# A change to a kernel

A Trainium2 kernel in raw Bass. Each change is traced through the code before it is run; then its result is given, and at the end why.

## The inputs

The reference program's inputs, by name, type and shape:

~~~text
x: float32 [6250, 128]
src: int32 [100000]
dst: int32 [100000]
edge_attr_16: float32 [100000, 16]
edge_attr_64: float32 [100000, 64]
edge_type_4: int32 [100000]
L0_gnn_eps: float32 []
L0_gnn_W1: float32 [128, 128]
L0_gnn_b1: float32 [128]
L0_gnn_gamma1: float32 [128]
L0_gnn_beta1: float32 [128]
L0_gnn_a1: float32 []
L0_gnn_W2: float32 [128, 128]
L0_gnn_b2: float32 [128]
L0_gnn_gamma2: float32 [128]
L0_gnn_beta2: float32 [128]
L0_gnn_a2: float32 []
L1_gnn_W_node: float32 [128, 128]
L1_gnn_b_node: float32 [128]
L1_gnn_W_edge: float32 [64, 128]
L1_gnn_b_edge: float32 [128]
L1_gnn_lyr_We: float32 [2, 128, 128]
L1_gnn_lyr_be: float32 [2, 128]
L1_gnn_lyr_W: float32 [2, 128, 128]
L1_gnn_att_src: float32 [2, 128]
L1_gnn_att_dst: float32 [2, 128]
L1_gnn_lyr_bias: float32 [2, 128]
L2_gnn_rel_emb: float32 [4, 8]
L2_gnn_W_l: float32 [4, 128, 512]
L2_gnn_b_l: float32 [4, 512]
L2_gnn_W_r: float32 [4, 128, 512]
L2_gnn_b_r: float32 [4, 512]
L2_gnn_W_e: float32 [4, 24, 512]
L2_gnn_att: float32 [4, 4, 128]
L2_gnn_bias: float32 [4, 128]
L2_gnn_gate: float32 [4]
L2_gnn_g1: float32 [128]
L2_gnn_bt1: float32 [128]
L2_gnn_g2: float32 [128]
L2_gnn_bt2: float32 [128]
L2_gnn_Wf1: float32 [128, 256]
L2_gnn_bf1: float32 [256]
L2_gnn_Wf2: float32 [256, 128]
L2_gnn_bf2: float32 [128]
L3_gnn_W: float32 [128, 128]
L3_gnn_b: float32 [128]
~~~

## The kernel

This version passes the check below. Parts that the changes do not touch are left out, as marked.

~~~python
from contextlib import ExitStack
import numpy as np
import concourse.bass as bass
import concourse.mybir as mybir
F32 = mybir.dt.float32
I32 = mybir.dt.int32
BF16 = mybir.dt.bfloat16
ALU = mybir.AluOpType
ACT = mybir.ActivationFunctionType
AX_X = mybir.AxisListType.X
ENG = mybir.EngineType
P = 128
# ... lines 13 to 21 left out
IT = P * G
# ... lines 23 to 25 left out
R, H, HC, DE, DR = 4, 4, 512, 16, 8
TROW = F + 2
ROW = F + 2
LROW = HC + H
# ... lines 30 to 38 left out
CHN = H * R
SPAN, FRONT, RUN = 32, 16, 4
NRUN, WIDE = SPAN // RUN, RUN * P
SCHUNKS = -(-(TILES + FRONT) // SPAN)
SGROUPS = -(-SCHUNKS // 4)
CST = 4 * SGROUPS
# ... lines 45 to 56 left out
    def up(self, by=1):
        self.n += by
        return self.h, by
    def at(self, count, by=1):
        return self.h, self.base + count * by
    def now(self):
        return self.h, self.n
# ... lines 64 to 92 left out
def make_constants(k):
# ... lines 94 to 101 left out
    with k.nc.Block() as block:
        @block.gpsimd
        def _(e):
# ... lines 105 to 115 left out
            e.iota(tmp[:, P + 1:2 * P + 1], pattern=[[0, H], [1, R], [0, NRUN]], base=0, channel_multiplier=0
# ... lines 117 to 132 left out
    for bank, (lo, hi) in zip(banks, HALVES):
# ... lines 134 to 138 left out
    for h, (bank, (lo, hi)) in enumerate(zip(banks, HALVES)):
# ... lines 140 to 142 left out
class Plan:
# ... lines 144 to 167 left out
    def begin(self):
        (self.dve, self.counted, self.summed, self.passing, self.spread, self.rowed, self.taued, self.turned,
         self.indexed, self.recs_in, self.keyed, self.edged, self.ended, self.joined, self.cast, self.stored
# ... lines 171 to 181 left out
    def sync(self, e):
        e.wait_ge(*self.cast.at(1))
        e.dma_start(self.local_rows[:, :].rearrange("(p g) q -> p (g q)", g=G), self.local16[:, :]
                    ).then_inc(*self.stored.up(16))
        e.wait_ge(*self.stored.at(1, 16))
# ... lines 187 to 299 left out
        for lo, hi, bank in ((0, 4, 0), (4, G, 1)):
# ... lines 301 to 336 left out
    for g, (lo, hi) in enumerate(GROUPS):
# ... lines 338 to 345 left out
    for g, (lo, hi) in enumerate(GROUPS):
# ... lines 347 to 350 left out
    for g, (lo, hi) in enumerate(GROUPS):
# ... lines 352 to 355 left out
    for g, (lo, hi) in enumerate(GROUPS):
# ... lines 357 to 364 left out
    for g, (lo, hi) in enumerate(GROUPS):
# ... lines 366 to 373 left out
    for lo, hi in QUARTERS:
        e.tensor_tensor(x3[:, lo:hi, :], x3[:, lo:hi, :], over(stat[:, lo:hi], F), ALU.subtract
                        ).then_inc(*centred.up())
    for j, (lo, hi) in enumerate(QUARTERS):
# ... lines 378 to 391 left out
    for j, (lo, hi) in enumerate(QUARTERS):
# ... lines 393 to 397 left out
def gather_rows(e, table, idx, rows, width, got, consumed):
    ring = len(rows)
    for i in range(PAIRS):
# ... lines 401 to 403 left out
        to = rows[j % ring]
        w = to.shape[1] // PAIR
        e.indirect_dma_start(
            to[:, n * w:n * w + width], None, table[:, :],
# ... lines 408 to 503 left out
        lo, hi = self.blocks(q)
# ... lines 505 to 515 left out
        lo, hi = self.blocks(q)
# ... lines 517 to 519 left out
        lo, hi = self.blocks(q)
# ... lines 521 to 666 left out
def gat_nodes(k, c, w, layer, x, gx, node, d_parts, bias, table):
    name = f"gat{layer}"
    g3, xw = blocks3(gx, GROW), GROW if layer else F
    with ExitStack() as pre:
# ... lines 671 to 682 left out
        dve, wn_turned, widened, folded, whole_in, stored = k.begin(
            "dve", "turned_in", "widened", "folded", "weighed", "stored")
        with k.nc.Block() as block:
            @block.sync
            def _(e):
                for dst, src in loads:
                    e.dma_start(dst, src).then_inc(*loaded.up(16))
                for j, (lo, hi) in enumerate(THREES):
                    e.wait_ge(*taken.at(j + 1))
                    e.dma_start(tv[lo:hi].rearrange("b p f -> p b f"), g3[:, lo:hi, 0:TROW]).then_inc(*stored.up(16))
                e.wait_ge(*stored.at(len(THREES), 16))
# ... lines 694 to 751 left out
def gat_edges(k, c, ed, name, acc, table, local_rows, d_parts, shift=None):
    with ExitStack() as mid:
# ... lines 754 to 764 left out
        span, met, rest = sb("span", 2 * CT, rows=1), sb("met", CT + 1, rows=1), sb("rest", CT + 1, rows=1)
# ... lines 766 to 781 left out
        with k.nc.Block() as block:
# ... lines 783 to 799 left out
            def _(e):
                for cn in range(CHUNKS):
# ... lines 802 to 818 left out
                    for to, col in ((row_f, fwd[:, P - 1:P]), (row_b, bwd[:, 0:1]), (row_w, whole[:, :])):
                        m = e.matmul(to, col, c["ident"][0:CT, 0:CT], start=True, stop=True)
# ... lines 821 to 1047 left out
def rel_tables(k, c, ed, w, x, acc, tabs, t, soft):
    left, right, attr_rows, type_rows = tabs[0:4]
    attr_in, score, edge_w, attp, gate = w["attr"], t["score"], t["edge_w"], t["attp"], t["gate"]
    with ExitStack() as pre:
# ... lines 1052 to 1058 left out
        att_f, att_parts = score[:, 0:2 * HC], sb("att_parts", 3 * HC, BF16, R)
        att_of_row = score[:, 2 * HC:3 * HC]
        w32, w_rest = score[:, 3 * HC:3 * HC + LROW], score[:, 3 * HC + LROW:3 * HC + 2 * LROW]
        attr32 = score[:, 3 * HC + 2 * LROW:3 * HC + 2 * LROW + EC]
        rel, wrel, att_all = sb("rel_emb", R, F32, DR), sb("rel_we", R * HC, F32, DR), sb("att_all", R * HC)
        w_lin, b_lin = ([sb(f"{n}{j}", R * H) for j in range(2)] for n in ("w_lin", "b_lin"))
# ... lines 1065 to 1095 left out
        stored = k.slots("row_out", 2)
        with k.nc.Block() as block:
            @block.sync
            def _(e):
# ... lines 1100 to 1105 left out
                for side, (wn, bn, tab) in enumerate(sides):
                    tview = tab[:, :].rearrange("(b p r) f -> b p (r f)", p=P, r=R)
                    for b in range(NB):
# ... lines 1109 to 1116 left out
                        e.dma_start(tview[b], out_rows[n % 2][:, :]).then_inc(*stored[n % 2].up(16))
                e.wait_ge(*packed.at(3, 16))
                for j in range(2):
                    e.wait_ge(*stored[j].at(NB, 16))
# ... lines 1121 to 1127 left out
            def _(e):
# ... lines 1129 to 1131 left out
                for n in range(2 * NB):
# ... lines 1133 to 1154 left out
                    e.matmul(k.psum[5 + n % 2][:, 0:R * H], cols[:, b * P:(b + 1) * P], w_lin[side][:, :], start=True,
                             stop=True).then_inc(*lin_product.up())
            @block.scalar
            def _(e):
# ... lines 1159 to 1163 left out
                store = lambda row, j, n: e.dma_start(row.rearrange("(p j) -> p j", j=n), part(j, n))
                for n in range(1 + R):
                    j = 0 if n == 0 else 1 + (n - 1) % 2
                    e.wait_ge(*typed.at(n + 1))
                    store(type_rows[n], j, SLOTS).then_inc(*part_out[j].up(16))
                e.wait_ge(*typed.at(1 + R))
                for f in range(DE):
# ... lines 1171 to 1180 left out
                    for n, j in enumerate((0, 1, 2, 0)):
                        store(attr_rows[n * DE + f], j, EC).then_inc(*part_out[j].up(16))
# ... lines 1183 to 1186 left out
            def _(e):
# ... lines 1188 to 1190 left out
                def gates():
# ... lines 1192 to 1197 left out
                    e.tensor_scalar(gq(8 + R, R), gq(8, R), 1.0 / H, None, ALU.mult).then_inc(*dve.up())
# ... lines 1199 to 1203 left out
                def between(n):
# ... lines 1205 to 1226 left out
                    for r in range(R):
# ... lines 1228 to 1231 left out
                        if n in (FOLD(r) + 2, FOLD(r) + 3):
# ... lines 1233 to 1236 left out
                            e.tensor_reduce(dst[:, r * H:(r + 1) * H], scratch[:, :].rearrange("p (h c) -> p h c", c=F),
# ... lines 1238 to 1248 left out
                for n in range(2 * NB):
# ... lines 1250 to 1254 left out
                    if n >= 2:
                        e.wait_ge(*stored[n % 2].at(n // 2, 16))
# ... lines 1257 to 1262 left out
                    e.tensor_tensor(ob[:, :].rearrange("p (r f) -> p r f", f=LROW)[:, :, HC:LROW],
                                    k.psum[5 + n % 2][:, 0:R * H].rearrange("p (r h) -> p r h", h=H),
                                    b_lin[side][:, :].rearrange("p (r h) -> p r h", h=H), ALU.add
                                    ).then_inc(*lin_biased.up())
class Softmax:
    def __init__(self, k, c, t, own):
        self.k, self.c, self.t = k, c, t
        sb = lambda n, w, dt=F32, rows=P: k.sb("soft_" + n, w, dt, rows, own)
        self.same, self.step = sb("same", WIDE + 1), sb("step", WIDE + 1)
        self.near01, self.near, self.far = sb("near01", WIDE), sb("near", WIDE), sb("far", WIDE)
        self.pen, self.val, self.top, self.tot, self.ex = (sb(n, WIDE) for n in ("pen", "val", "top", "tot", "ex"))
        self.carry, self.tiny = sb("carry", 1), sb("tiny", 1)
        self.code, self.pick = sb("code", SGROUPS * WIDE, BF16), sb("pick", WIDE)
        self.parts = sb("parts", 4 * P)
        self.heads, self.by_type = sb("heads", 16), sb("by_type", H * R)
        self.ratio, self.ratios = sb("ratio", SGROUPS * R), sb("ratios", SGROUPS * R * 16)
# ... lines 1279 to 1288 left out
    def place(self, k, own):
        sb = lambda n, w, dt=F32: k.sb("soft_" + n, w, dt, P, own)
        spare = lambda g: self.t["score"][:, g * WIDE:(g + 1) * WIDE].bitcast(I32)
        self.key_i, self.key_g, self.typ_g = spare(SGROUPS - 1), spare(SGROUPS - 3), spare(SGROUPS - 2)
        self.typ_i = sb("typ_i", WIDE, I32)[:, :]
        self.key = self.other = self.pick
        self.last_i = sb("last_i", SGROUPS, I32)
        self.straight_w = sb("straight_w", 3 * NRUN * P, BF16)
        self.score, self.lin = ([sb(f"{n}{j}", P) for j in range(2)] for n in ("score", "lin"))
# ... lines 1298 to 1313 left out
    def prepare_vector(self, e, edge_w, gate):
        c, dve, r9 = self.c, self.dve, self.rows9
        for t in (self.same, self.straight_w, self.parts, self.zcarry, self.first_m, self.last_m, self.first_z,
                  self.last_z, *self.score, *self.lin):
            e.memset(t[:, :], 0.0).then_inc(*dve.up())
        e.memset(self.t["score"][:, (SGROUPS - 1) * WIDE:SGROUPS * WIDE], 0.0).then_inc(*dve.up())
# ... lines 1320 to 1325 left out
        e.tensor_reduce(self.heads[:, :], c["ident"][:, :].rearrange("p (a u) -> p a u", u=NRUN), AX_X, ALU.add
# ... lines 1327 to 1329 left out
        e.tensor_reduce(self.pick[:, 0:H * NRUN].rearrange("p (h u) -> p h u", u=NRUN),
                        c["ident"][:, :].rearrange("p (h r u) -> p h u r", r=R, u=NRUN), AX_X, ALU.add
# ... lines 1332 to 1338 left out
        for u in range(NRUN):
            to = self.straight_w[:, :].rearrange("p (q v h r w) -> p q v h r w", q=3, v=NRUN, h=H, r=R)[:, :, u]
            for q in range(3):
                e.tensor_copy(to[:, q, :, :, u], over(tails[:, q, :], R)).then_inc(*dve.up())
# ... lines 1343 to 1352 left out
    def sync_keys(self, e, cn, keys, types):
# ... lines 1354 to 1357 left out
        for to, src in ((self.key_i, keys), (self.typ_i, types)):
            rows = src[cn * SPAN:(cn + 1) * SPAN, :].rearrange("(u j) q -> u (j q)", j=RUN)
            e.dma_start(to, rows.unsqueeze(0).to_broadcast([CHN, NRUN, WIDE])).then_inc(*self.keys_in.up(16))
    def sync_codes(self, e, g, keys, types):
        if g:
            e.wait_ge(*self.coded.at(g))
        for n in range(4):
            for to, src in ((self.key_g, keys), (self.typ_g, types)):
                rows = src[(4 * g + n) * SPAN:(4 * g + n + 1) * SPAN, :].rearrange("(u j) q -> u (j q)", j=RUN)
                e.dma_start(to[n * 32:(n + 1) * 32, :], rows.unsqueeze(0).to_broadcast([H, NRUN, WIDE])
                            ).then_inc(*self.codes_in.up(16))
    def flags_vector(self, e, cn, n):
# ... lines 1370 to 1376 left out
        if n == 23:
            e.wait_ge(*self.copied.at(2 * (cn + 1)))
            e.tensor_tensor(self.same[:, 1:WIDE], self.key[:, 1:WIDE], self.key[:, 0:WIDE - 1], ALU.is_equal
                            ).then_inc(*dve.up())
            e.wait_ge(*dve.now())
            e.tensor_scalar(self.step[:, 1:WIDE], self.same[:, 1:WIDE], -1.0, BIG, ALU.add, ALU.mult
# ... lines 1383 to 1387 left out
        if n == 25:
            e.tensor_scalar(self.far[:, :], self.key[:, :], self.key[:, WIDE - 1:WIDE], -BIG, ALU.not_equal, ALU.mult
# ... lines 1390 to 1419 left out
        if n == 29 and cn % 2 == 0 and 0 < cn <= 2 * SGROUPS:
# ... lines 1421 to 1423 left out
            e.tensor_tensor(self.other[:, :], self.key_g, self.last_i[:, g:g + 1].to_broadcast([P, WIDE]),
                            ALU.not_equal).then_inc(*dve.up())
            e.wait_ge(*dve.now())
            e.scalar_tensor_tensor(out=self.code[:, g * WIDE:(g + 1) * WIDE], in0=self.other[:, :], scalar=9.0,
                                   in1=self.typ_g, op0=ALU.mult, op1=ALU.add).then_inc(*self.coded.up())
    def flags_tensor(self, e, cn, n):
        if n == 26:
# ... lines 1431 to 1435 left out
            e.matmul(small[0:1, 2 * P:3 * P], self.key[:, WIDE - 1:WIDE], ident[:, :], start=True, stop=True
                     ).then_inc(*self.keys_rowed.up())
    def straight_tensor(self, e, cn, u, feats, feat_in, W):
        first = cn * SPAN - FRONT + u * RUN
        if first < 0 or first >= TILES:
            return
        j, at, wide = first // BATCH, first % BATCH * P, min(RUN, TILES - first) * P
# ... lines 1443 to 1447 left out
        for q, half in enumerate((0, 0, 1)):
            m = e.matmul(self.k.psum[BANK_V][:, 0:wide], self.straight_w[:, (q * NRUN + u) * P:(q * NRUN + u + 1) * P],
# ... lines 1450 to 1452 left out
    def straight_of(self, cn, n):
        by = self.lin[cn % 2][:, :].rearrange("p (j h u) -> p j h u", h=H, u=NRUN)
        return by[:, n % RUN:n % RUN + PAIR, :, n // RUN]
    def chunk_tensor(self, e, cn, n):
        k, c, small = self.k, self.c, self.k.psum[BANK_S]
        if n == 1:
            e.wait_ge(*self.chunk_scored.at(R * (cn + 1)))
            for j in range(RUN):
                m = e.matmul(k.psum[BANK_V][:, j * P:(j + 1) * P], self.top[:, j * P:(j + 1) * P], c["ident"][:, :],
                             start=False, stop=(j == RUN - 1))
            m.then_inc(*self.turned.up())
        for at, end in ((3, self.top[:, WIDE - 1:WIDE]), (7, self.tot[:, 0:1]), (13, self.top[:, WIDE - 1:WIDE]),
# ... lines 1465 to 1472 left out
        if n == 24:
            e.wait_ge(*self.weighed.at(cn + 1))
            e.matmul(small[:, 0:WIDE], self.parts[:, cn % 4 * P:(cn % 4 + 1) * P], self.ex[:, :], start=True, stop=True
                     ).then_inc(*self.grouped.up())
    def chunk_scalar(self, e, cn, n):
# ... lines 1478 to 1491 left out
        if n == 25:
            e.wait_ge(*self.grouped.at(cn + 1))
            part, at = slice(cn % 4 * 32, (cn % 4 + 1) * 32), cn // 4 * WIDE
            e.copy(self.t["score"][part, at:at + WIDE], self.k.psum[BANK_S][part, 0:WIDE]).then_inc(*self.group_out.up())
    def chunk_vector(self, e, cn, n):
# ... lines 1497 to 1512 left out
        if n == 0:
            lin, sc = self.lin[cn % 2], self.score[cn % 2]
# ... lines 1515 to 1517 left out
            by_type = self.top[:, :].rearrange("p (a r u) -> p a r u", r=R, u=NRUN)
            for r in range(R):
                e.tensor_copy(by_type[:, :, r], sc[:, :].rearrange("p (a u) -> p a u", u=NRUN)
                              ).then_inc(*self.chunk_scored.up())
        if n == 2:
# ... lines 1523 to 1528 left out
            e.tensor_tensor_scan(self.top[:, :], self.step[:, 0:WIDE], self.val[:, :], -BIG, ALU.add, ALU.max
# ... lines 1530 to 1537 left out
        if n == 6:
            merge(self.near, self.top, ALU.add, ALU.max, dve)
            e.tensor_tensor_scan(back(self.tot, 0, WIDE), back(self.step, 1, WIDE + 1), back(self.top, 0, WIDE), -BIG,
# ... lines 1541 to 1557 left out
        if n == 12:
            e.wait_ge(*self.exped.at(cn + 1))
            e.tensor_tensor_scan(self.top[:, :], self.same[:, 0:WIDE], self.ex[:, :], 0.0, ALU.mult, ALU.add
# ... lines 1561 to 1572 left out
        if n == 16:
            merge(self.near01, self.top, ALU.mult, ALU.add, dve)
            e.tensor_tensor_scan(back(self.tot, 0, WIDE), back(self.step, 1, WIDE + 1), back(self.top, 0, WIDE), -BIG,
# ... lines 1576 to 1601 left out
    def mend_vector(self, e):
# ... lines 1603 to 1617 left out
        by = self.k.psum[BANK_S][:, 0:n].rearrange("p (h r g c) -> p r g c h", h=H, r=R, c=4)
        out = self.ratios[:, :].rearrange("p (r g c h) -> p r g c h", r=R, c=4, h=H)
        heads = self.heads[:, :].rearrange("p (c h) -> p c h", h=H)
        for r in range(R):
            for g in range(SGROUPS):
# ... lines 1623 to 1626 left out
    def mend_group_vector(self, e, g, done):
        part, code = self.t["score"][:, g * WIDE:(g + 1) * WIDE], self.code[:, g * WIDE:(g + 1) * WIDE]
        e.wait_ge(*self.group_out.at(min(4 * (g + 1), SCHUNKS)))
        for r in range(R):
            e.wait_ge(*self.dve.now())
            e.tensor_scalar(self.pick[:, :], code, float(r), self.ratio[:, r * SGROUPS + g:r * SGROUPS + g + 1],
# ... lines 1633 to 1636 left out
def rel_scores(k, c, ed, w, tabs, t, acc, soft):
    left, right, attr_rows, type_rows = tabs[0:4]
    edge_w, attp, gate = t["edge_w"], t["attp"], t["gate"]
    with ExitStack() as mid:
# ... lines 1641 to 1661 left out
        with k.nc.Block() as block:
            @block.gpsimd
            def _(e):
                for i in range(TILES):
                    j, n = divmod(i, PAIR)
                    for tab, idx, to, got, used in ((right, ed["idx_r"], rights, right_in, edge_made),
# ... lines 1668 to 1671 left out
                        e.indirect_dma_start(
                            to[j % NG][:, n * LROW:(n + 1) * LROW], None, tab[:, :],
                            bass.IndirectOffsetOnAxis(ap=idx[:, i:i + 1], axis=0)).then_inc(*got[j % NG].up(16))
            @block.sync
            def _(e):
                for j in range(-(-TILES // BATCH)):
# ... lines 1678 to 1682 left out
                    if j % 8 == 4 and j // 8 < SGROUPS:
                        soft.sync_codes(e, j // 8, w["keys"], w["types"])
                    if j >= NF:
                        e.wait_ge(*edge_made.at((j - NF + 1) * BATCH))
                        e.wait_ge(*soft.straightened.at((j - NF + 1) * BATCH // RUN))
# ... lines 1688 to 1695 left out
            def _(e):
                for i in range(TILES):
# ... lines 1698 to 1709 left out
                    if i >= NE:
                        e.wait_ge(*scored.at(i - NE + 1))
                    e.matmul(k.psum[bank_a[i % NE]][:, 0:HC], types[j % NF][0:3 * R, n * P:(n + 1) * P], attp[:, :],
                             start=True, stop=True).then_inc(*soft.att_made.up())
                    cn, n = place(i)
                    if n % RUN == 1 and n > 1:
                        soft.straight_tensor(e, cn, n // RUN - 1, feats, feat_in, W)
                    if n == 1 and cn:
                        soft.straight_tensor(e, cn - 1, NRUN - 1, feats, feat_in, W)
                    if cn:
                        soft.chunk_tensor(e, cn - 1, n)
                    soft.flags_tensor(e, cn, n)
                cn, n = place(TILES - 1)
                for u in range((n - 1) // RUN, NRUN):
                    soft.straight_tensor(e, cn, u, feats, feat_in, W)
            @block.scalar
            def _(e):
                for i in range(TILES):
                    e.wait_ge(*summed.at(i + 1))
                    if i >= NA:
                        e.wait_ge(*scored.at(i - NA + 1))
                    e.activation(positive[i % NA][:, :], side(lefts, i), ACT.Relu, scale=0.8).then_inc(*relued.up())
                    cn, n = place(i)
                    if cn:
                        soft.chunk_scalar(e, cn - 1, n)
            @block.vector
            def _(e):
                def mask(j):
                    e.wait_ge(*feat_in[j % NF].at(3 * (j // NF + 1), 16))
                    both = feats[j % NF][:, :].rearrange("p (a q) -> p a q", q=W)
                    e.tensor_tensor(both, both, types[j % NF][:, :].unsqueeze(1).to_broadcast([P, 2, W]), ALU.mult
                                    ).then_inc(*masked.up())
                for i in range(TILES + AHEAD):
                    cn, n = place(i)
                    if i < TILES:
                        if i == 0:
                            mask(0)
                            soft.prepare_vector(e, edge_w, gate)
                        if i % BATCH == 0 and i + BATCH < TILES:
                            mask(i // BATCH + 1)
                        j, xs = i // PAIR, side(lefts, i)
                        if i % PAIR == 0:
                            e.wait_ge(*left_in[j % NG].at(PAIR * (j // NG + 1), 16))
                            e.wait_ge(*right_in[j % NG].at(PAIR * (j // NG + 1), 16))
                            e.tensor_tensor(soft.straight_of(cn, n), tail(lefts, j), tail(rights, j), ALU.add
                                            ).then_inc(*lin_added.up())
                        e.wait_ge(*edge_made.at(i + 1))
                        e.tensor_tensor(xs, xs, k.psum[bank_x[i % NX]][:, 0:HC], ALU.add).then_inc(*summed.up())
                        if cn and n:
                            soft.chunk_vector(e, cn - 1, n)
                        soft.flags_vector(e, cn, n)
                    if i >= AHEAD:
                        at = i - AHEAD
                        pos, (cs, ns) = positive[at % NA], place(at)
                        e.wait_ge(*relued.at(at + 1))
                        e.wait_ge(*soft.att_made.at(at + 1))
                        for h in range(H):
                            s = slice(h * F, (h + 1) * F)
                            col = ns % RUN * 32 + h * NRUN + ns // RUN
                            d = e.tensor_tensor_reduce(out=pos[:, s], in0=pos[:, s], in1=k.psum[bank_a[at % NE]][:, s],
                                                       scale=1.0, scalar=0.0, op0=ALU.mult, op1=ALU.add,
                                                       accum_out=soft.score[cs % 2][:, col:col + 1])
                        d.then_inc(*scored.up())
                    if i < TILES and cn and n == 0:
                        soft.chunk_vector(e, cn - 1, 0)
                soft.chunk_vector(e, SCHUNKS - 1, 0)
def rel_sum(k, c, ed, left, pair_w, soft, t, acc):
    with ExitStack() as late:
        NG, NS, NBANK, FIX, FETCH, TURN = 15, 3, 5, 24, 72, 100
        rows = [k.sb(f"msg{j}", PAIR * LROW, ctx=late) for j in range(NG)]
        hot = [k.sb(f"rhot{j}", PAIR * P, ctx=late) for j in range(NS)]
        hotw = [(soft.val, soft.top), (soft.ex, soft.same), (soft.step, soft.pen)]
        by_pair, weight = [soft.near, soft.far], [soft.near01, soft.tot]
        got = k.slots("pool_dma", NG)
        weights_in, stored = k.slots("pool_dma_w", 2), k.slots("w_stored", 2)
        filled, hot_made, scaled_v, scaled_s, product, added, fixed, turned, placed = k.begin(
            "filled", "hot_made", "scaled_v", "scaled_s", "product", "added", "fixed", "turned", "placed")
        (brow_made,) = k.begin("biased")
        LAST, NBATCH = SCHUNKS - 1, PAIRS // PAIR
        (chained,) = k.begin("dve")
# ... lines 1790 to 1795 stand in the diff
                def fetch(g):
                    e.wait_ge(*stored[g % 2].at(16 * (g // 2 + 1), 16))
                    if g >= 2:
                        e.wait_ge(*turned.at(g - 1))
                    e.indirect_dma_start(
                        by_pair[g % 2][:, :], None, pair_w[0:(g + 1) * P, :],
                        bass.IndirectOffsetOnAxis(ap=ed["weight_row"][:, g:g + 1], axis=0)).then_inc(*weights_in[g % 2].up(16))
                for i in range(PAIRS):
                    j, n = divmod(i, PAIR)
                    if i == NG * PAIR:
                        fetch(0)
                    g, where = part_of(i)
                    if where == FETCH and g + 1 < G:
                        fetch(g + 1)
                    if n == 0 and j >= NG:
                        e.wait_ge(*product.at(j - NG + 1))
                    e.indirect_dma_start(
                        rows[j % NG][:, n * LROW:(n + 1) * LROW], None, left[:, :],
                        bass.IndirectOffsetOnAxis(ap=ed["pidx"][:, i:i + 1], axis=0)).then_inc(*got[j % NG].up(16))
            @block.sync
            def _(e):
                for g in range(SGROUPS):
# ... lines 1818 to 1830 stand in the diff
            def _(e):
                def put(g):
                    e.wait_ge(*turned.at(g + 1))
                    e.copy(weight[g % 2][:, :], k.psum[BANK_T][:, 0:WIDE]).then_inc(*placed.up())
                e.wait_ge(*brow_made.at(R))
                e.copy(blocks3(acc, ROW)[:, :, 0:F], brow.unsqueeze(1).to_broadcast([P, NB, F])).then_inc(*filled.up())
                for n in range(SPAN):
                    soft.chunk_scalar(e, LAST, n)
# ... lines 1839 to 1844 stand in the diff
                    if where == 0 or j == 0:
                        e.wait_ge(*placed.at(g + 1))
                    if where == TURN + 2 and g + 1 < G:
                        put(g + 1)
                    e.wait_ge(*hot_made.at(j + 1))
                    if j >= NS:
                        e.wait_ge(*product.at(j - NS + 1))
                    for n in range(PAIR):
                        for h in (2, 3):
                            m = e.mul(hotw[j % NS][n][:, h * P:(h + 1) * P], hot[j % NS][:, n * P:(n + 1) * P],
                                      weight_of(j * PAIR + n, h))
                    m.then_inc(*scaled_s.up())
            @block.tensor
            def _(e):
                def turn(g):
                    e.wait_ge(*weights_in[g % 2].at(g // 2 + 1, 16))
                    if g:
                        e.wait_ge(*placed.at(g))
                    for h in range(H):
                        m = e.transpose(k.psum[BANK_T][:, h * P:(h + 1) * P], by_pair[g % 2][:, h * P:(h + 1) * P],
                                        c["ident"][:, :])
                    m.then_inc(*turned.up())
                for n in range(SPAN):
                    soft.chunk_tensor(e, LAST, n)
                soft.mend_tensor(e)
                e.wait_ge(*soft.valued.at(SCHUNKS))
                turn(0)
                for j in range(NBATCH):
                    g, where = part_of(j * PAIR)
                    if where == TURN and g + 1 < G:
                        turn(g + 1)
                    e.wait_ge(*got[j % NG].at(PAIR * (j // NG + 1), 16))
                    if j >= NBANK:
                        e.wait_ge(*added.at(j - NBANK + 1))
                    e.wait_ge(*scaled_v.at(j + 1))
                    e.wait_ge(*scaled_s.at(j + 1))
                    for n in range(PAIR):
                        for h in range(H):
                            m = e.matmul(k.psum[j % NBANK][:, n * F:(n + 1) * F], hotw[j % NS][n][:, h * P:(h + 1) * P],
                                         rows[j % NG][:, n * LROW + h * F:n * LROW + (h + 1) * F], start=(h == 0),
                                         stop=(h == H - 1))
                    m.then_inc(*product.up())
            @block.vector
            def _(e):
                e.tensor_scalar(brow, brow, gate[:, 8:9], None, ALU.mult).then_inc(*brow_made.up())
                for r in range(1, R):
                    e.wait_ge(*brow_made.now())
                    e.scalar_tensor_tensor(out=brow, in0=t["b_row"][:, r * F:(r + 1) * F], scalar=gate[:, 8 + r:9 + r],
                                           in1=brow, op0=ALU.mult, op1=ALU.add).then_inc(*brow_made.up())
                for n in range(1, SPAN):
                    soft.chunk_vector(e, LAST, n)
                soft.mend_vector(e)
                soft.mend_group_vector(e, 0, fixed)
                for i in range(NBATCH + 2):
                    if i < NBATCH:
                        g, where = part_of(i * PAIR)
                        if where == 0 or i == 0:
                            e.wait_ge(*placed.at(g + 1))
                        if where == FIX and g + 1 < SGROUPS:
                            soft.mend_group_vector(e, g + 1, fixed)
                        if i >= NS:
                            e.wait_ge(*scaled_s.at(i - NS + 1))
                            e.wait_ge(*product.at(i - NS + 1))
                        mine = ed["local"][:, i * PAIR:(i + 1) * PAIR]
                        for n in range(PAIR):
                            m = e.tensor_scalar(hot[i % NS][:, n * P:(n + 1) * P], c["node_iota"][:, :], mine[:, n:n + 1], None,
                                                ALU.is_equal)
                        m.then_inc(*hot_made.up())
                        for n in range(PAIR):
                            for h in range(2):
                                m = e.tensor_scalar(hotw[i % NS][n][:, h * P:(h + 1) * P], c["node_iota"][:, :],
                                                    mine[:, n:n + 1], weight_of(i * PAIR + n, h), ALU.is_equal, ALU.mult)
                        m.then_inc(*scaled_v.up())
                    b = i - 2
                    if b >= 0:
                        if b * PAIR % BATCH == 0:
                            at = k.regs(ENG.DVE, ed["acc_row"], b * PAIR, BATCH, (NB - 1) * ROW)
                        e.wait_ge(*product.at(b + 1))
                        for n in range(PAIR):
                            into = acc[:, bass.ds(at[(b * PAIR + n) % BATCH], F)]
# ... lines 1925 to 1927 left out
def ffn_and_nodes(k, c, ed, w, x, acc, h, dinv, bias, table):
    with ExitStack() as own:
# ... lines 1930 to 1938 left out
        u_row, gain, after = row(0), row(2), row(3)
# ... lines 1940 to 1955 left out
        product, silued, second, taken, mapped, stored = k.begin(
            "product", "silued", "second", "taken", "rowed", "stored")
        at_norm = lambda turn, g: normed.at(turn * NB + GROUPS[g][1])
        with k.nc.Block() as block:
            @block.sync
            def _(e):
# ... lines 1962 to 1964 left out
                for g, (lo, hi) in enumerate(GROUPS):
                    e.wait_ge(*mapped.at(g + 1))
                    e.dma_start(tv[lo:hi].rearrange("b p f -> p b f"), h3[:, lo:hi, :]).then_inc(*stored.up(16))
                e.wait_ge(*stored.at(ng, 16))
# ... lines 1969 to 1980 left out
            def _(e):
# ... lines 1982 to 1998 left out
                def outer(g):
# ... lines 2000 to 2003 left out
                    for b in range(lo, hi):
                        to, at = k.psum[4 + g % 2][:, (b - lo) * P:(b - lo + 1) * P], (b - lo) * P
                        e.matmul(to, cols[:, b * P:(b + 1) * P], diag[:, :], start=True, stop=False)
                        e.matmul(to, z[:, at:at + P], wf2[:, 0:F], start=False, stop=False)
                        m = e.matmul(to, z[:, 4 * P + at:5 * P + at], wf2[:, F:D2], start=False, stop=True)
# ... lines 2009 to 2148 left out
def relational_layer(k, c, ed, w, x, acc, tabs):
    with ExitStack() as own:
        t = {"score": k.sb("score", IT * H, ctx=own), "gate": k.sb("gate", 8 + 4 * R, ctx=own),
# ... lines 2152 to 2160 left out
class Ending:
    def __init__(self, k, x, acc, h, dinv, bias, out, own):
# ... lines 2163 to 2165 left out
        self.relued, self.mixed, self.stored = k.begin("relued", "mixed", "stored")
# ... lines 2167 to 2194 left out
    def sync(self, e):
        for g, (lo, hi) in enumerate(GROUPS):
            e.wait_ge(*self.norm.normed(g))
            if hi < NB:
                e.dma_start(self.out[lo * P:hi * P, :].rearrange("(b p) f -> p b f", p=P),
                            blocks3(self.val)[:, lo:hi, :]).then_inc(*self.stored.up(16))
            else:
                e.dma_start(self.out[lo * P:N, :], self.val[0:LAST, lo * P:NP]).then_inc(*self.stored.up(16))
        e.wait_ge(*self.stored.at(len(GROUPS), 16))
# ... lines 2204 to 2210 left out
def build(nc, w, out, tables):
    with ExitStack() as ctx:
# ... lines 2213 to 2226 left out
        relational_layer(k, c, ed, w, x, acc, (tables["left"], tables["right"], tables["attr_rows"],
                                               tables["type_rows"], tables["pair_w"]))
# ... lines 2229 to 2235 left out
def kernel(**inputs):
# ... lines 2237 to 2245 left out
    arrays["last_keys"] = keys[SPAN - 1::SPAN, P - 1].reshape(SGROUPS, 4).T
# ... lines 2247 to 2256 left out
    tables = {
        "gat": nc.dram_tensor("gat_table", (NP, TROW), F32, kind="Internal").ap(),
        "gcn": nc.dram_tensor("gcn_table", (NP, F), F32, kind="Internal").ap(),
        "left": nc.dram_tensor("left_table", (NP * R, LROW), F32, kind="Internal").ap(),
        "right": nc.dram_tensor("right_table", (NP * R, LROW), F32, kind="Internal").ap(),
        "attr_rows": nc.dram_tensor("attr_rows", (4 * DE, EP), BF16, kind="Internal").ap(),
        "type_rows": nc.dram_tensor("type_rows", (1 + R, P * SLOTS), BF16, kind="Internal").ap(),
        "pair_w": nc.dram_tensor("pair_w", (IT, H * P), F32, kind="Internal").ap(),
        "local_rows": nc.dram_tensor("local_rows", (IT, P), BF16, kind="Internal").ap(),
# ... lines 2266 to 2268 left out
~~~

## The check

Each version is built for the chip and then run in the instruction-level simulator with its race detector on. The run must end, and the outputs must be finite and agree with the reference within bounds. A version can fail by a data race, a semaphore race, a deadlock, NaN or inf, wrong values, a read of memory that it has not written, or a refusal by the build. The simulator fills memory that was never written with NaN and refuses most reads of bytes that still belong to an earlier tile.

## Change 1, to the kernel above

~~~diff
--- before.py
+++ after.py
@@ -1790,6 +1790,13 @@
         gate, brow = t["gate"], t["b_row"][:, 0:F]
         part_of = lambda i: divmod(i + FRONT, P)
         weight_of = lambda i, h: weight[part_of(i)[0] % 2][:, h * P + part_of(i)[1]:h * P + part_of(i)[1] + 1]
+        def store(e, g, n):
+            for h in range(H):
+                lo = n * 32 + h * NRUN
+                to = pair_w[g * P + n * 32:g * P + (n + 1) * 32, h * P:(h + 1) * P]
+                e.dma_start(to.rearrange("(u j) q -> u j q", j=RUN),
+                            t["score"][lo:lo + NRUN, g * WIDE:(g + 1) * WIDE].rearrange(
+                                "u (j q) -> u j q", q=P)).then_inc(*stored[g % 2].up(16))
         with k.nc.Block() as block:
             @block.gpsimd
             def _(e):
@@ -1818,13 +1825,8 @@
                     if g >= 2:
                         e.wait_ge(*stored[g % 2].now())
                     e.wait_ge(*fixed.at(g + 1))
-                    for n in range(4):
-                        for h in range(H):
-                            lo = n * 32 + h * NRUN
-                            to = pair_w[g * P + n * 32:g * P + (n + 1) * 32, h * P:(h + 1) * P]
-                            e.dma_start(to.rearrange("(u j) q -> u j q", j=RUN),
-                                        t["score"][lo:lo + NRUN, g * WIDE:(g + 1) * WIDE].rearrange(
-                                            "u (j q) -> u j q", q=P)).then_inc(*stored[g % 2].up(16))
+                    for n in range(4 if g else 2):
+                        store(e, g, n)
                 for j in range(2):
                     e.wait_ge(*stored[j].now())
             @block.scalar
@@ -1839,6 +1841,9 @@
                     if n == 21:
                         soft.mend_scalar(e)
                 soft.mend_exp_scalar(e)
+                e.wait_ge(*fixed.at(1))
+                for n in (2, 3):
+                    store(e, 0, n)
                 put(0)
                 for j in range(NBATCH):
                     g, where = part_of(j * PAIR)
~~~

### Trace

1. Hunks in order.
 - Hunk 1 adds `store(e, g, n)`: four DMAs (one per head) from `t["score"]` partitions `n*32+h*NRUN` on, group columns `g*WIDE`, into `pair_w`, each adding 16 to `stored[g % 2]`.
 - Hunk 2, sync: the loop over `n` becomes `range(4 if g else 2)`, so group 0 issues `n` = 0, 1 only.
 - Hunk 3, scalar: after `soft.mend_exp_scalar(e)` come a wait `fixed.at(1)`, the stores `n` = 2, 3 of group 0, then `put(0)`.

2. Shapes and legality of the new helper. NRUN = 32/4 = 8 and WIDE = 512. For `n` = 2, `h` = 3, `lo` = 64+24 = 88, so partitions 88 to 95 are read. The target is 32 rows, viewed as 8 x 4 x 128, and the source is 8 x 4 x 128. This equals the removed body term by term. The issuer is ACT, which the Trainium skill's DMA page gives as an HWDGE issuer for plain copies; both sides are in SBUF and DRAM. Together sync (`n` 0, 1) and scalar (`n` 2, 3) cover all 128 rows of group 0 once. No operand is new in kind.

3. Is the source ready for the scalar engine's stores? Vector runs `soft.mend_group_vector(e, 0, fixed)`, and sync already uses `fixed.at(g + 1)` as the gate before reading group `g`. Scalar now waits on `fixed.at(1)`, the same gate. The interior of `mend_group_vector` is partly left out, but the gate is identical. The read of `score` is ordered by `e.wait_ge(*fixed.at(1))`.

4. Could the new scalar wait lock up? Vector's group 0 mend needs `group_out`, which scalar raises inside `chunk_scalar(LAST, n)`, and the printed scalar order has `mend_scalar` and `mend_exp_scalar` before the new wait. Vector does not need `placed` until `i == 0` of its later loop. So `fixed` reaches 1, scalar issues its stores, and then `put(0)` waits on `turned.at(1)`. Tensor's `turn(0)` needs `weights_in[0]`; `fetch(0)` needs `stored[0].at(16, 16)` = base + 256. The supply is 8 DMAs from sync and 8 from scalar, 256 in all. No cycle appears.

5. Does `fetch(0)` still read complete rows? Its wait is 256 above base, and only group 0 can supply this before `fetch(0)`: group 2 stores wait on `fixed.at(3)`, which vector raises at `where == FIX` of group 1, far behind `placed.at(1)`, itself behind `fetch(0)`. All 16 stores must land, from both queues.

6. Next, the waits that use `now()`. `up()` adds to `self.n` as each instruction is written, while `now()` returns `self.n` at that point in the code. The sync body stands before the scalar body. So when sync writes its waits, the 8 scalar increments (128) are not yet in `stored[0].n`. Taking base 0:
 - g = 2: `now()` gives 128 where the full count is 256.
 - g = 4: 128+256 = 384 where the full count is 512.
 - After the loop, `stored[0].now()` is again 128 short.
 `stored[1]` is written by sync alone and stays exact.

7. Is the g = 2 wait of 128 dangerous? Sync and scalar increments are unordered with each other, so 128 could be met by any eight of sixteen DMAs. However, sync passed `fixed.at(2)` for g = 1 first. Vector raises that at position 24 of group 0 (`part_of` starts at 16, so a few trips in), after its `i == 0` wait on `placed.at(1)`. That goes back through `put(0)`, `turned`, `weights_in[0]` and `fetch(0)`'s wait for 256. Hence stored[0] is already 256 when sync gets there. The wait is weak but harmless.

8. The g = 4 wait of 384: sync passed `fixed.at(4)` for g = 3, raised at FIX of group 2, after `placed.at(3)`, which comes after `fetch(2)` waited `at(32, 16)` = 512. Closed in the same manner. Any even group followed by another group is covered by this chain.

9. The final pair of waits has no later `fixed` in front of it when the last group is even. Then its 16 stores go out on sync just before `stored[0].now()`. What is the parity of SGROUPS? `fetch` runs to `g + 1 < G` and waits for stores that run to SGROUPS, and `pair_w` has `IT = P * G` rows, so G and SGROUPS agree. `((0, 4, 0), (4, G, 1))` gives G above 4. `ratios` folds 64 columns per group from one bank of 512, so at most 8. `attr32` ends at 3*512 + 2*516 + EC = 2568 + EC within 512*G columns, so G is at least 6. If EC equals the tile count (its line is left out), G = 6 needs more than 624 tiles and 3193 columns against 3072, which does not fit; 7 and 8 remain. Writing the second range to `G` instead of 8 suggests 7, but the defining line is left out.

10. With SGROUPS = 7, by hand: stored[0] stands at 768 before group 6 (three even groups of 256). Group 6 adds 16 DMAs, to 1024. Sync's closing wait is 128 + 3*256 = 896, so it needs only half of these increments. The Trainium skill's DMA page says completion is not FIFO per issuing engine, and that an intermediate semaphore value does not tell which bytes have landed. So 896 can be met by different sets of increments of the sixteen stores in flight: an ambiguous wait. `fetch(6)` waits `at(64, 16)` = 1024 and still reads whole rows, so values stay right.

11. With SGROUPS = 8 the last group is 7, on the exact `stored[1]`, and group 6 is covered by the chain through `fixed.at(8)`; then nothing would be left ambiguous on printed lines. Later users of the slots take their base after the scalar block was written, though the base code is left out.

12. Weighing. Data movement, gates and liveness hold. The one fault is the `now()` undercount by 128 on `stored[0]`, which turns the closing sync wait into one that unordered DMA increments can meet if the last group is even, the likelier parity. The expected failure is therefore a semaphore race at that wait; a pass remains possible if SGROUPS is even.

Verdict before the run: it fails with a semaphore race (chance of passing: 27 in 100).

### Result

The version failed with a semaphore race.

~~~text
SemaphoreRace: SP (I-89584) waits for semaphore $247 w_stored0 >= 896, which can be met by SP (I-89567) (incremented it to 784), SP (I-89568) (incremented it to 800), SP (I-89569) (incremented it to 816), SP (I-89570) (incremented it to 832), SP (I-89571) (incremented it to 848), SP (I-89572) (incremented it to 864), SP (I-89573) (incremented it to 880), SP (I-89574) (incremented it to 896) and also by SP (I-89575) (incremented it to 912), SP (I-89576) (incremented it to 928), SP (I-89577) (incremented it to 944), SP (I-89578) (incremented it to 960), SP (I-89579) (incremented it to 976), SP (I-89580) (incremented it to 992), SP (I-89581) (incremented it to 1008), SP (I-89582) (incremented it to 1024): on hardware the wait may pass after either.
~~~

## Trying a fix

Steps 6 and 10 found it: the closing `stored[0].now()` in the sync body is written before scalar's eight stores are counted, so SP (I-89584) waits for 896 instead of 1024, while the sixteen increments 784 to 1024 are in flight. Explicit counts through `at` do not depend on writing order.

~~~diff
--- before.py
+++ after.py
@@ -1824,10 +1824,10 @@
                 for g in range(SGROUPS):
                     if g >= 2:
-                        e.wait_ge(*stored[g % 2].now())
+                        e.wait_ge(*stored[g % 2].at(16 * (g // 2), 16))
                     e.wait_ge(*fixed.at(g + 1))
                     for n in range(4 if g else 2):
                         store(e, g, n)
                 for j in range(2):
-                    e.wait_ge(*stored[j].now())
+                    e.wait_ge(*stored[j].at(16 * ((SGROUPS + 1 - j) // 2), 16))
             @block.scalar
             def _(e):
~~~

The sync waits on `stored[0]` become 256 and 512 before groups 2 and 4, 768 before group 6, and 1024 at the close, each the full sum of what can be in flight. `stored[1]` keeps its old counts, three groups giving 768. All increments have issuers that need no later sync wait, so no deadlock appears. The remaining risk is a hidden fault in left-out lines around the scalar stores, which looks small. Chance of passing: 93 in 100.

The patched version passed the check.

The run confirms that full counts end the race (no chip ran the patched version). The patch cures the fault: scalar keeps its stores, and the closing `stored[0]` wait now needs all sixteen increments of group 6, which gives up only an early end of sync. The changed waits before groups 2, 4 and 6 were not tested alone, and the trace already holds the first two closed by other waits.

## Why change 1 failed

The rule that decides it is the one in the message: a wait must not be one that different increments can meet. The Trainium skill's DMA page adds that completion is not FIFO per issuing engine. Before the change sync issued every store, so `now()` was exact.

On a chip the printed code shows no harm: `fetch(g)` waits `at(16 * (g // 2 + 1), 16)`, 1024 for g = 6, before reading `pair_w`, and sync issues nothing after. No chip run shows this.

The trace in hindsight. Steps 6 and 10 decided it, and they hold. One detail of step 4 is loose: the group 0 mend's own wait is for `group_out` at 4, which `chunk_scalar` raises for chunks 0 to 3 in `rel_scores`, not for `LAST`; the patched version, which keeps the scalar stores, ran to the end. Steps 7 and 8 recount correctly: the waits of 128 and 384 stand behind `fetch(0)` at 256 and `fetch(2)` at 512, through `placed` and `fixed`, and the message names neither. Step 9 leaned on left-out lines for the parity, with EC as a guess; four even groups ending at 1024, the last one followed directly by the closing wait, settle seven groups. Step 3 relied on the gate of a partly unseen mend, and the patched version keeps that gate.

To carry over. When increments of a semaphore move to an engine body written later, recount each `now()` written earlier: it misses them, and a wait left short over several DMAs in flight can be met by different ones. A short wait is harmless where, as in steps 7 and 8, an earlier wait in the chain before it already needed the full count.
